# A change to a kernel

A Trainium2 kernel in Tile for eight cores. Each change is traced through the code before it is run; then its result is given, and at the end why.

## The inputs

From the reference program:

~~~python
kernel_name = 'mk_xattn_ffn_d2_seqx_r8_5345d4'
~~~

The reference program's inputs, by name, type and shape, before any split over the cores:

~~~text
x: bfloat16 [128, 64, 128]
ctx_1024: bfloat16 [128, 64, 128]
L0_xattn_wq: bfloat16 [128, 128]
L0_xattn_wk: bfloat16 [128, 128]
L0_xattn_wv: bfloat16 [128, 128]
L0_xattn_wo: bfloat16 [128, 128]
L0_ffn_w1: bfloat16 [512, 128]
L0_ffn_b1: bfloat16 [512]
L0_ffn_w2: bfloat16 [128, 512]
L0_ffn_b2: bfloat16 [128]
L1_xattn_ln1_g: bfloat16 [128]
L1_xattn_ln1_b: bfloat16 [128]
L1_xattn_ln2_g: bfloat16 [128]
L1_xattn_ln2_b: bfloat16 [128]
L1_xattn_Wq: bfloat16 [128, 1024]
L1_xattn_Wkv: bfloat16 [128, 2048]
L1_xattn_Wo: bfloat16 [1024, 128]
L1_ffn_Wg: bfloat16 [128, 8]
L1_ffn_bg: bfloat16 [8]
L1_ffn_W1: bfloat16 [8, 128, 512]
L1_ffn_b1: bfloat16 [8, 512]
L1_ffn_W2: bfloat16 [8, 512, 128]
L1_ffn_b2: bfloat16 [8, 128]
~~~

## The kernel

This version passes the check below.

~~~python
import numpy as np
import ml_dtypes
import concourse.bass as bass
import concourse.tile as tile
from concourse import mybir
BF = mybir.dt.bfloat16
F32 = mybir.dt.float32
F16 = mybir.dt.float16
AF = mybir.ActivationFunctionType
ALU = mybir.AluOpType
AX = mybir.AxisListType
EPS = 1e-5
RZ_MIN, RZ_MAX = 1e-20, 1e20
def input_shard_spec():
    s = ("core_a", "core_b", "hbm")
    return {"x": (s, None, None), "ctx_1024": (s, None, None)}
def _consts():
    L = 64
    t = np.arange(L)
    F = np.zeros((L, L))
    Fs = np.zeros((L, L))
    I1 = np.zeros((L, L))
    I2 = np.zeros((L, L))
    rows = [("re", f) for f in range(33)] + [("im", f) for f in range(1, 32)]
    for r, (kind, f) in enumerate(rows):
        th = 2 * np.pi * f * t / L
        re, im = np.cos(th), -np.sin(th)
        if f in (0, 32):
            im = np.zeros(L)
        cf = (1.0 if f in (0, 32) else 2.0) / L
        F[:, r] = re if kind == "re" else im
        Fs[:, r] = im if kind == "re" else re
        I1[r] = cf * np.cos(th)
        sgn = 1.0 if kind == "re" else -1.0
        I2[r] = -cf * sgn * (-np.sin(th))
    bd = lambda m: np.kron(np.eye(2), m)
    ident = np.eye(128)
    bm = np.kron(np.eye(16), np.ones((8, 8)))
    sel = np.zeros((128, 8))
    sel[np.arange(128), np.arange(128) % 8] = 1.0
    perm = [(2 * h2 + hp) * 8 + d for hp in range(2) for d in range(8) for h2 in range(8)]
    c16 = np.concatenate([bd(F), bd(Fs), bd(I1), bd(I2), ident], axis=1).astype(np.float16)
    cb = np.concatenate([ident, bm[:, perm], ident[:, perm]], axis=1).astype(ml_dtypes.bfloat16)
    return c16, cb, sel.astype(np.float32)
def kernel(tc, ins, outs):
    nc = tc.nc
    out = outs[0]
    NT, GT = 8, 4
    x, ctx = ins["x"], ins["ctx_1024"]
    c16_np, cb_np, sel_np = _consts()
    c16_d = nc.inline_tensor(c16_np, name="c16_const")
    cb_d = nc.inline_tensor(cb_np, name="cb_const")
    sel_d = nc.inline_tensor(sel_np, name="sel_const")
    from contextlib import ExitStack, nullcontext
    st = ExitStack()
    cp = st.enter_context(tc.sbuf_pool(name="const", bufs=1))
    ps = st.enter_context(tc.psum_pool(name="ps", bufs=2))
    psb = st.enter_context(tc.psum_pool(name="psb", bufs=1))
    wk = st.enter_context(tc.sbuf_pool(name="work", bufs=2))
    wk2 = st.enter_context(tc.sbuf_pool(name="work2", bufs=1))
    wkh = st.enter_context(tc.sbuf_pool(name="workh", bufs=4))
    wkb = st.enter_context(tc.sbuf_pool(name="workb", bufs=3))
    wk1 = st.enter_context(tc.sbuf_pool(name="work1", bufs=1))
    V, A, G, T, S = nc.vector, nc.scalar, nc.gpsimd, nc.tensor, nc.sync
    def mm(g, name="mm", shape=None, dt=F32):
        return ps.tile(shape or [128, 512], dt, tag="mm%d" % g, name=name)
    def big(g, name):
        return psb.tile([128, 1024], F32, tag="big%d" % g, name=name)
    def wt(g, shape, dt, nm):
        return wk.tile(shape, dt, tag="%s_%d" % (nm, g), name=nm)
    def wt2(g, shape, dt, nm):
        return wk2.tile(shape, dt, tag="%s_%d" % (nm, g), name=nm)
    def f2k(g, shape, nm, dt=F32):
        return wkh.tile(shape, dt, tag="f2k%d" % g, name=nm)
    def b4k(g, shape, nm):
        return wkb.tile(shape, BF, tag="b4k%d" % g, name=nm)
    def b8k(g, k, shape, nm):
        return wk1.tile(shape, BF, tag="b8k%d%d" % (g, k), name=nm)
    X = cp.tile([128, NT, 128], BF, name="X")
    C = cp.tile([128, NT, 128], BF, name="C")
    xt = x[:, :, :].rearrange("(i c) l d -> (c l) i d", c=2)
    ct = ctx[:, :, :].rearrange("(i c) l d -> (c l) i d", c=2)
    c16 = cp.tile([128, 640], F16, name="c16")
    cb = cp.tile([128, 384], BF, name="cb")
    S.dma_start(X[:, 0:4], xt[:, 0:4])
    A.dma_start(C[:, 0:4], ct[:, 0:4])
    S.dma_start(c16[:], c16_d[:, :])
    A.dma_start(cb[:], cb_d[:, :])
    def load(name, shape, ap, eng=S, dt=BF):
        t = cp.tile(shape, dt, name=name)
        eng.dma_start(t[:], ap)
        return t
    wq = load("wq", [128, 128], ins["L0_xattn_wq"][:, :])
    wkk = load("wkk", [128, 128], ins["L0_xattn_wk"][:, :], A)
    S.dma_start(X[:, 4:8], xt[:, 4:8])
    A.dma_start(C[:, 4:8], ct[:, 4:8])
    wv = load("wv", [128, 128], ins["L0_xattn_wv"][:, :])
    wo = load("wo", [128, 128], ins["L0_xattn_wo"][:, :])
    sel = load("sel", [128, 8], sel_d[:, :], dt=F32)
    F2, Fbd = c16[:, 0:256], c16[:, 0:128]
    I1, I2, id16 = c16[:, 256:384], c16[:, 384:512], c16[:, 512:640]
    ident, bmask, identP = cb[:, 0:128], cb[:, 128:256], cb[:, 256:384]
    rowp = cp.tile([36, 128], BF, name="rowp")
    for k, nm in enumerate(["ln1_g", "ln1_b", "ln2_g", "ln2_b"]):
        S.dma_start(rowp[32 + k : 33 + k, :], ins["L1_xattn_" + nm][:].unsqueeze(0))
    S.dma_start(rowp[0:32, :], ins["L1_ffn_b1"][:, :].rearrange("e (c f) -> (e c) f", f=128))
    w1 = load("w1", [128, 4, 128], ins["L0_ffn_w1"][:, :].rearrange("(c p) d -> p c d", p=128))
    w2 = load("w2", [128, 512], ins["L0_ffn_w2"][:, :])
    b1m = cp.tile([8, 4, 512], BF, name="b1m")
    G.memset(b1m[:], 0.0)
    for i in range(4):
        for k in (i, 4 + i):
            S.dma_start(b1m[k : k + 1, i], ins["L0_ffn_b1"][:].unsqueeze(0))
    b2f = load("b2f", [128, 128], ins["L0_ffn_b2"][:].partition_broadcast(128))
    wall = b8k(1, 1, [128, 4096], "wall")
    Wq, Wkv = wall[:, 0:1024], wall[:, 1024:3072]
    Wo = wall[:, 3072:4096].rearrange("p (c d) -> p c d", c=8)
    S.dma_start(Wq, ins["L1_xattn_Wq"][:, :])
    S.dma_start(Wkv, ins["L1_xattn_Wkv"][:, :])
    S.dma_start(Wo, ins["L1_xattn_Wo"][:, :].rearrange("(c p) d -> p c d", p=128))
    Wg = load("Wg", [128, 8], ins["L1_ffn_Wg"][:, :])
    bg = load("bg", [128, 8], ins["L1_ffn_bg"][:].partition_broadcast(128))
    b2m = cp.tile([32, 4, 128], BF, name="b2m")
    G.memset(b2m[:], 0.0)
    for i in range(4):
        S.dma_start(b2m[8 * i : 8 * i + 8, i], ins["L1_ffn_b2"][:, :])
    W1 = cp.tile([128, 8, 512], BF, name="W1")
    W2 = cp.tile([128, 8, 4, 128], BF, name="W2")
    for e in range(0, 8, 4):
        S.dma_start(W1[:, e : e + 4], ins["L1_ffn_W1"][e : e + 4, :, :].rearrange("e d f -> d e f"))
        S.dma_start(W2[:, e : e + 4], ins["L1_ffn_W2"][e : e + 4, :, :].rearrange("e (c p) d -> p e c d", p=128))
    ones = cp.tile([128, 128], F32, name="ones")
    V.memset(ones[:], 1.0)
    nhalf = cp.tile([128, 8], F32, name="nhalf")
    V.memset(nhalf[:], -0.5)
    m1536 = cp.tile([128, 1], F32, name="m1536")
    V.memset(m1536[:], -1536.0)
    def rpow(out_ap, in_ap, n):
        return G.tensor_tensor(out=out_ap, in0=in_ap, in1=nhalf[:, :n], op=ALU.pow)
    XR = cp.tile([128, NT, 128], F32, name="XR")
    X3 = cp.tile([128, NT, 128], F32, name="X3")
    kvT = cp.tile([128, 16, 2, 64], BF, name="kvT")
    kva = cp.tile([128, 16, 132], BF, name="kva")
    V.memset(kva[:, :, 128:129], 1.0)
    vecs = cp.tile([128, 36], F32, name="vecs")
    def prep_vecs(g):
        pv = mm(g, "pv", [128, 36], BF)
        T.transpose(pv[:], rowp[:], ident[0:36, 0:36])
        V.tensor_copy(vecs[:], pv[:])
    b1e = vecs[:, 0:32]
    lnv = [vecs[:, 32 + k : 33 + k] for k in range(4)]
    def quant_w(g, w, nm):
        s = wt(g, [128, 1], F32, "ws" + nm)
        wa = wt2(g, [128, 512], BF, "ctxT")
        A.activation(wa[:], w, AF.Abs, accum_out=s[:])
        p = mm(g, "pw" + nm, [128, 1])
        T.matmul(p[:], ones[:], s[:], start=True, stop=True)
        mean = cp.tile([128, 1], F32, name="mw" + nm)
        V.tensor_scalar(mean[:], p[:], 1.0 / 65536.0, 1e-5, op0=ALU.mult, op1=ALU.max)
        sc = wt(g, [128, 1], F32, "sc" + nm)
        V.reciprocal(sc[:], mean[:])
        t1 = f2k(g, [128, 512], "wt1")
        V.tensor_scalar(t1[:], w, sc[:], -1.0, op0=ALU.mult, op1=ALU.max)
        q = wt2(g, [128, 512], F16, "cf")
        V.tensor_scalar(q[:], t1[:], 1.0, 1536.0, op0=ALU.min, op1=ALU.add)
        p2 = mm(g, "pwt", None, F16)
        for c in range(4):
            T.transpose(p2[:, c * 128 : (c + 1) * 128], q[:, c * 128 : (c + 1) * 128], id16)
        qT = cp.tile([128, 512], BF, name="qT" + nm)
        A.activation(qT[:], p2[:], AF.Identity, bias=m1536[:])
        return qT, mean
    AB = cp.tile([128, 2, 16, 128], BF, name="AB")
    Ah, Bh = AB[:, 0], AB[:, 1]
    def prep_heads(g):
        WT = [b4k(g, [128, 8, 128], "WT%d" % k) for k in range(3)]
        for k, src in enumerate([Wq, Wkv[:, 0:1024], Wkv[:, 1024:2048]]):
            p = mm(g, "pT", [128, 1024], BF)
            for c in range(8):
                T.transpose(p[:, c * 128 : (c + 1) * 128], src[:, c * 128 : (c + 1) * 128], ident)
            A.activation(WT[k][:].rearrange("p c d -> p (c d)"), p[:], AF.Copy)
        for k in range(4):
            r, c0 = (k % 2) * 64, (k // 2) * 4
            p = big(g, "pA")
            for j in range(4):
                c = c0 + j
                T.matmul(p[:, j * 128 : (j + 1) * 128], WT[0][r : r + 64, c], WT[1][r : r + 64, c], start=True, stop=True)
                T.matmul(p[:, 512 + j * 128 : 640 + j * 128], WT[2][r : r + 64, c], Wo[r : r + 64, c], start=True, stop=True)
            dst = AB[:].rearrange("p x (c two) d -> p two x c d", two=2)[:, k % 2, :, c0 : c0 + 4]
            A.activation(dst, p[:].rearrange("p (x c d) -> p x c d", x=2, c=4), AF.Copy)
    def stats(g, src, dst_mv, n):
        st6 = wt(g, [128, n, 6], F32, "st6")
        for j in range(n):
            V.bn_stats(st6[:, j], src[:, j])
            V.bn_aggr(dst_mv[:, j], st6[:, j])
    qw = {}
    def prep(g):
        if g == 0:
            qw[1] = quant_w(g, w1[:].rearrange("p c d -> p (c d)"), "1")
            qw[2] = quant_w(g, w2[:], "2")
        else:
            prep_heads(g)
    def l0_attn(g):
        t0 = g * GT
        sl = slice(t0, t0 + GT)
        mv = wt(g, [128, 8, 2], F32, "mv8")
        stats(g, X[:, sl], mv[:, 0:4], 4)
        stats(g, C[:, sl], mv[:, 4:8], 4)
        rr = wt(g, [128, 8], F32, "rr8")
        V.tensor_scalar(rr[:], mv[:, :, 1], EPS, None, op0=ALU.add)
        rpow(rr[:], rr[:], 8)
        pcf = mm(g, "pcf")
        pct = mm(g, "pct")
        for j in range(4):
            T.matmul(pcf[:, j * 128 : (j + 1) * 128], C[:, t0 + j], Fbd, start=True, stop=True)
        for j in range(4):
            T.matmul(pct[:, j * 128 : (j + 1) * 128], C[:, t0 + j], ident, start=True, stop=True)
        cf = wt2(g, [128, 512], BF, "cf")
        A.activation(cf[:], pcf[:], AF.Copy)
        ctxT = wt2(g, [128, 512], BF, "ctxT")
        A.activation(ctxT[:], pct[:], AF.Copy)
        pk = mm(g, "pk")
        for j in range(4):
            T.matmul(pk[:, j * 128 : (j + 1) * 128], cf[:, j * 128 : (j + 1) * 128], wkk[:], start=True, stop=True)
        kf = f2k(g, [128, 4, 128], "kf")
        A.activation(kf[:].rearrange("p i d -> p (i d)"), pk[:], AF.Copy)
        px = big(g, "px")
        for j in range(4):
            xn = wt(g, [128, 128], F16, "xn")
            V.tensor_scalar(xn[:], X[:, t0 + j], mv[:, j, 0:1], rr[:, j : j + 1], op0=ALU.subtract, op1=ALU.mult)
            T.matmul(px[:, j * 256 : (j + 1) * 256], xn[:], F2, start=True, stop=True)
        xf = wt2(g, [128, 1024], F16, "xf")
        A.activation(xf[:], px[:], AF.Copy)
        pq = big(g, "pq")
        for k in range(8):
            T.matmul(pq[:, k * 128 : (k + 1) * 128], xf[:, k * 128 : (k + 1) * 128], wq[:], start=True, stop=True)
        pr = wt2(g, [128, 4, 2, 128], BF, "pr")
        V.tensor_tensor(
            pr[:], pq[:].rearrange("p (u a c) -> p u a c", u=4, a=2),
            kf[:].unsqueeze(2).to_broadcast([128, 4, 2, 128]), op=ALU.mult,
        )
        pc = mm(g, "corr")
        for j in range(4):
            T.matmul(pc[:, j * 128 : (j + 1) * 128], pr[:, j, 0], I1, start=True, stop=False)
            T.matmul(pc[:, j * 128 : (j + 1) * 128], pr[:, j, 1], I2, start=False, stop=True)
        pcn = mm(g, "pcn", None, BF)
        for j in range(4):
            cn = wt(g, [128, 128], BF, "cn")
            G.tensor_scalar(cn[:], C[:, t0 + j], mv[:, 4 + j, 0:1], rr[:, 4 + j : 5 + j], op0=ALU.subtract, op1=ALU.mult)
            T.transpose(pcn[:, j * 128 : (j + 1) * 128], cn[:], ident)
        A.activation(
            kvT[:, 8 * g : 8 * g + 8, 0], pcn[:].rearrange("p (b l) -> p b l", l=64), AF.Identity, scale=lnv[0], bias=lnv[1]
        )
        pvt = mm(g, "pvt")
        T.matmul(pvt[:], wv[:], ctxT[:], start=True, stop=True)
        VT = wt2(g, [128, 4, 128], BF, "VT")
        A.activation(VT[:].rearrange("p i d -> p (i d)"), pvt[:], AF.Copy)
        prep(g)
        pcv = pc[:].rearrange("p (b l) -> p b l", l=64)
        mx = wt(g, [128, 8, 8], F32, "mx")
        for b in range(8):
            V.max(mx[:, b], pcv[:, b])
        dd = f2k(g, [128, 8, 64], "dd")
        V.tensor_tensor(dd[:], pcv, mx[:, :, 0:1].to_broadcast([128, 8, 64]), op=ALU.subtract)
        E = wt2(g, [128, 8, 64], BF, "E0")
        A.activation(E[:], dd[:], AF.Exp)
        mk = wt2(g, [128, 8, 64], BF, "mk")
        V.tensor_tensor(mk[:], pcv, mx[:, :, 3:4].to_broadcast([128, 8, 64]), op=ALU.is_ge)
        V.tensor_tensor(mk[:], mk[:], E[:], op=ALU.mult)
        w8 = wt(g, [128, 8, 8], F32, "w8")
        V.tensor_reduce(w8[:], mk[:].rearrange("p b (a s) -> p b s a", s=8), axis=AX.X, op=ALU.add)
        z = wt(g, [128, 8], F32, "z")
        V.tensor_reduce(z[:], w8[:], axis=AX.X, op=ALU.add)
        V.reciprocal(z[:], z[:])
        wn = wt(g, [128, 8, 2, 8], F32, "wn")
        for k in range(2):
            V.tensor_tensor(wn[:, :, k], w8[:], z[:].unsqueeze(2).to_broadcast([128, 8, 8]), op=ALU.mult)
        wnf = wn[:].rearrange("p b k s -> p b (k s)")
        Tm = wt(g, [128, 8, 8], F32, "Tm")
        V.tensor_scalar(Tm[:], wnf[:, :, 0:8], sel[:, 0:1], None, op0=ALU.mult)
        for d0 in range(1, 8):
            V.scalar_tensor_tensor(Tm[:], wnf[:, :, 8 - d0 : 16 - d0], sel[:, d0 : d0 + 1], Tm[:], op0=ALU.mult, op1=ALU.add)
        Tb = b4k(g, [128, 8, 16, 8], "Tb")
        G.tensor_copy(Tb[:, 0:4], Tm[:, 0:4].unsqueeze(2).to_broadcast([128, 4, 16, 8]))
        A.activation(Tb[:, 4:8], Tm[:, 4:8].unsqueeze(2).to_broadcast([128, 4, 16, 8]), AF.Copy)
        pm = big(g, "pm")
        for b in range(8):
            T.matmul(pm[:, b * 128 : (b + 1) * 128], Tb[:, b].rearrange("p h d -> p (h d)"), identP, start=True, stop=True)
        Mb = wt2(g, [128, 8, 128], BF, "Mb")
        V.tensor_tensor(
            Mb[:], pm[:].rearrange("p (b d) -> p b d", b=8),
            bmask.unsqueeze(1).to_broadcast([128, 8, 128]), op=ALU.mult,
        )
        po = mm(g, "pov")
        for b in range(8):
            for hp in range(2):
                T.matmul(
                    po[hp * 64 : hp * 64 + 64, b * 64 : b * 64 + 64],
                    VT[:, b // 2, (b % 2) * 64 : (b % 2) * 64 + 64], Mb[:, b, hp * 64 : hp * 64 + 64],
                    start=True, stop=True,
                )
        ot = wt2(g, [128, 4, 128], BF, "cf")
        A.activation(ot[:].rearrange("p i d -> p (i d)"), po[:], AF.Copy)
        py = mm(g, "py")
        for j in range(4):
            T.matmul(py[:, j * 128 : (j + 1) * 128], ot[:, j], wo[:], start=True, stop=True)
        V.tensor_tensor(XR[:, sl], py[:].rearrange("p (i d) -> p i d", i=4), X[:, sl], op=ALU.add)
    def dbl_ln_scale(g, mv):
        a = wt(g, [128, 4], F32, "dla")
        V.tensor_scalar(a[:], mv[:, :, 1], EPS, EPS, op0=ALU.add, op1=ALU.mult)
        V.tensor_tensor(a[:], a[:], mv[:, :, 1], op=ALU.add)
        r = wt(g, [128, 4], F32, "dlr")
        return r, rpow(r[:], a[:], 4)
    def ffn(g):
        (w1T, mw1), (w2T, mw2) = qw[1], qw[2]
        t0 = g * GT
        sl = slice(t0, t0 + GT)
        mv = wt(g, [128, 4, 2], F32, "mv4")
        stats(g, XR[:, sl], mv, 4)
        XC = f2k(g, [128, 4, 128], "XC")
        nm = wt(g, [128, 4], F32, "nm")
        V.tensor_scalar(nm[:], mv[:, :, 0], -1.0, None, op0=ALU.mult)
        for j in range(4):
            if j % 2 == 0:
                A.activation(XC[:, j], XR[:, t0 + j], AF.Identity, bias=nm[:, j : j + 1])
            else:
                V.tensor_scalar(XC[:, j], XR[:, t0 + j], nm[:, j : j + 1], None, op0=ALU.add)
        r1, pow1 = dbl_ln_scale(g, mv)
        am = wt(g, [128, 4], F32, "am")
        V.tensor_reduce(am[:], XC[:], axis=AX.X, op=ALU.max, apply_absolute_value=True)
        V.tensor_tensor(am[:], am[:], r1[:], op=ALU.mult)
        V.tensor_scalar(am[:], am[:], 1e-5, 1.0 / 127.0, op0=ALU.max, op1=ALU.mult)
        ral = wt(g, [128, 2, 4], F32, "ral")
        al = wt(g, [128, 2, 4], F32, "al")
        V.tensor_copy(al[:, 0], am[:])
        V.tensor_scalar(al[:, 1], am[:], mw1[:], None, op0=ALU.mult)
        V.reciprocal(ral[:], al[:])
        qs = wt(g, [128, 4], F32, "qs")
        V.tensor_tensor(qs[:], ral[:, 0], r1[:], op=ALU.mult)
        hl = wt(g, [128, 8], BF, "hl")
        V.tensor_copy(hl[:, 0:4], ral[:, 1])
        V.tensor_tensor(hl[:, 4:8], ral[:, 1], hl[:, 0:4], op=ALU.subtract)
        pal = mm(g, "pal", [8, 128], BF)
        T.transpose(pal[:], hl[:], ident)
        alT = wt(g, [8, 128], BF, "alT")
        V.tensor_copy(alT[:], pal[:])
        pq = mm(g, "pq1", None, F16)
        for j in range(4):
            q = wt(g, [128, 128], F16, "q1")
            V.tensor_scalar(q[:], XC[:, j], qs[:, j : j + 1], 1536.0, op0=ALU.mult, op1=ALU.add)
            T.transpose(pq[:, j * 128 : (j + 1) * 128], q[:], id16)
        qT = wt2(g, [128, 512], BF, "ctxT")
        V.tensor_scalar(qT[:], pq[:], -1536.0, None, op0=ALU.add)
        with tc.issue_after(pow1.ins):
            G.tensor_tensor(XR[:, sl], XR[:, sl], b2f[:].unsqueeze(1).to_broadcast([128, 4, 128]), op=ALU.add)
        for hf in range(2):
            ssq = wt(g, [128, 2], F32, "ssq")
            ah = wt(g, [128, 2], F32, "ah")
            pb = big(g, "ph")
            hs = []
            for u in range(2):
                j = 2 * hf + u
                ph = pb[:, u * 512 : u * 512 + 512]
                T.matmul(ph, qT[:, j * 128 : (j + 1) * 128], w1T[:], start=True, stop=False)
                T.matmul(ph, alT[:], b1m[:, j], start=False, stop=True)
                h = f2k(g, [128, 512], "h")
                A.activation(h[:], ph, AF.Gelu, scale=al[:, 1, j : j + 1])
                V.tensor_reduce(ah[:, u : u + 1], h[:], axis=AX.X, op=ALU.max, apply_absolute_value=True)
                sq = wt2(g, [128, 1024], BF, "pr")
                A.activation(sq[:, 0:512], h[:], AF.Square, accum_out=ssq[:, u : u + 1])
                hs.append(h)
            V.tensor_scalar(ssq[:], ssq[:], 1.0 / 512.0, EPS, op0=ALU.mult, op1=ALU.add)
            rh = wt(g, [128, 2], F32, "rh")
            rpow(rh[:], ssq[:], 2)
            V.tensor_tensor(ah[:], ah[:], rh[:], op=ALU.mult)
            V.tensor_scalar(ah[:], ah[:], 1e-5, 1.0 / 127.0, op0=ALU.max, op1=ALU.mult)
            q2s = wt(g, [128, 2], F32, "q2s")
            V.reciprocal(q2s[:], ah[:])
            V.tensor_tensor(q2s[:], q2s[:], rh[:], op=ALU.mult)
            V.tensor_scalar(ah[:], ah[:], mw2[:], None, op0=ALU.mult)
            for u in range(2):
                j = 2 * hf + u
                q2 = wt(g, [128, 512], F16, "q2")
                V.tensor_scalar(q2[:], hs[u][:], q2s[:, u : u + 1], 1536.0, op0=ALU.mult, op1=ALU.add)
                pq2 = mm(g, "pq2", None, F16)
                for c in range(4):
                    T.transpose(pq2[:, c * 128 : (c + 1) * 128], q2[:, c * 128 : (c + 1) * 128], id16)
                q2T = wt(g, [128, 512], BF, "q2T")
                if u == 0:
                    V.tensor_scalar(q2T[:], pq2[:], -1536.0, None, op0=ALU.add)
                else:
                    A.activation(q2T[:], pq2[:], AF.Identity, bias=m1536[:])
                py = mm(g, "py2", [128, 128])
                for c in range(4):
                    T.matmul(
                        py[:], q2T[:, c * 128 : (c + 1) * 128], w2T[:, c * 128 : (c + 1) * 128], start=(c == 0), stop=(c == 3)
                    )
                V.scalar_tensor_tensor(XR[:, t0 + j], py[:], ah[:, u : u + 1], XR[:, t0 + j], op0=ALU.mult, op1=ALU.add)
    rz = cp.tile([128, 16, 8], F32, name="rz")
    lTs, Gts, UTs = {}, {}, {}
    def attn_pre(g, behind=None):
        t0 = g * GT
        sl = slice(t0, t0 + GT)
        mv = wt(g, [128, 4, 2], F32, "mv4")
        stats(g, XR[:, sl], mv, 4)
        r2, _ = dbl_ln_scale(g, mv)
        pl = mm(g, "pl", None, BF)
        for j in range(4):
            ln = wt(g, [128, 128], BF, "ln")
            V.tensor_scalar(ln[:], XR[:, t0 + j], mv[:, j, 0:1], r2[:, j : j + 1], op0=ALU.subtract, op1=ALU.mult)
            with tc.issue_after(behind.ins) if behind is not None else nullcontext():
                T.transpose(pl[:, j * 128 : (j + 1) * 128], ln[:], ident)
        lT = wt2(g, [128, 512], BF, "lT")
        V.tensor_scalar(lT[:], pl[:], lnv[2], lnv[3], op0=ALU.mult, op1=ALU.add)
        G.tensor_copy(kvT[:, 8 * g : 8 * g + 8, 1], lT[:].rearrange("p (b l) -> p b l", l=64))
        lTs[g] = lT
        Gts[g] = [b8k(g, k, [128, 8, 512], "Gt") for k in range(2)]
    def g_chunk(g, h2):
        if g == 0 and h2 % 2 == 1:
            for u in range(2):
                pg = mm(0, "pg1")
                T.matmul(pg[:], Ah[:, 2 * h2 + u], lTs[g][:], start=True, stop=True)
                V.tensor_copy(Gts[g][h2 // 4][:, 2 * (h2 % 4) + u], pg[:])
            return
        pg = big(h2 % 2 if g else 0, "pg")
        for u in range(2):
            T.matmul(pg[:, u * 512 : (u + 1) * 512], Ah[:, 2 * h2 + u], lTs[g][:], start=True, stop=True)
        dst = Gts[g][h2 // 4][:, 2 * (h2 % 4) : 2 * (h2 % 4) + 2].rearrange("p h l -> p (h l)")
        A.activation(dst, pg[:], AF.Copy)
    def attn_kv(g, b4):
        pkv = mm(g, "pkv", None, BF)
        b0 = 8 * g + b4 * 4
        for b in range(4):
            T.transpose(pkv[:, b * 128 : (b + 1) * 128], kvT[:, b0 + b].rearrange("p a l -> p (a l)"), ident)
        V.tensor_copy(kva[:, b0 : b0 + 4, 0:128], pkv[:].rearrange("p (b d) -> p b d", b=4))
    def attn_batch(g, lb):
        bb = 8 * g + lb
        j, b = lb // 2, lb % 2
        t = g * GT + j
        if b == 0:
            UTs[t] = b4k(g, [128, 16, 2, 64], "UT")
        UT = UTs[t]
        kb = kvT[:, bb].rearrange("p a l -> p (a l)")
        early = g == 0 and lb < 3
        pS = big(0 if early else lb % 2, "pS")
        for k in range(2):
            T.matmul(pS[:, k * 512 : (k + 1) * 512], kb, Gts[g][k][:, :, lb * 64 : lb * 64 + 64], start=True, stop=True)
        E = wt(g, [128, 1024], BF, "E")
        A.activation(E[:], pS[:], AF.Exp, scale=0.125)
        for k in range(8):
            T.matmul(pS[:, k : k + 1], E[:, k * 128 : (k + 1) * 128], kva[:, bb, 128:129], start=True, stop=True)
        V.reciprocal(rz[:, bb], pS[:, 0:8])
        Un = wt(g, [128, 8, 128], BF, "Un")
        for k0 in (0, 4):
            pu = mm(0, "pu")
            for k in range(4):
                T.matmul(
                    pu[:, k * 128 : (k + 1) * 128], E[:, (k0 + k) * 128 : (k0 + k + 1) * 128], kva[:, bb, 0:128],
                    start=True, stop=True,
                )
            V.tensor_tensor(
                Un[:, k0 : k0 + 4], pu[:].rearrange("p (k d) -> p k d", k=4),
                rz[:, bb, k0 : k0 + 4].unsqueeze(2).to_broadcast([128, 4, 128]), op=ALU.mult,
            )
        pt = mm(0 if early else 1, "pt", [128, 1024], BF)
        for k in range(8):
            last = T.transpose(pt[:, k * 128 : (k + 1) * 128], Un[:, k], ident)
        ptv = pt[:].rearrange("p (h q) -> p h q", q=64)
        if b == 0:
            V.tensor_copy(UT[:, :, b], ptv)
        else:
            A.activation(UT[:, :, b], ptv, AF.Copy)
        if b == 1:
            attn_out(g, t, UT, 0 if early else 1)
        return last
    def attn_out(g, t, UT, tag):
        po = mm(tag, "po", [128, 128])
        for h in range(16):
            T.matmul(po[:], UT[:, h].rearrange("p b q -> p (b q)"), Bh[:, h], start=(h == 0), stop=(h == 15))
        V.tensor_tensor(X3[:, t], po[:], XR[:, t], op=ALU.add)
    def attn_flag():
        lo = f2k(0, [128, 128], "lo")
        rzf = rz[:].rearrange("p b k -> p (b k)")
        V.tensor_scalar(lo[:], rzf, RZ_MIN, None, op0=ALU.is_ge)
        cnt = wt(0, [128, 1], F32, "cnt")
        V.scalar_tensor_tensor(lo[:], rzf, RZ_MAX, lo[:], op0=ALU.is_le, op1=ALU.mult, accum_out=cnt[:])
        pf = mm(0, "pf", [1, 1])
        T.matmul(pf[:], cnt[:], ones[:, 0:1], start=True, stop=True)
        flag = wt(0, [1, 1], mybir.dt.int32, "flag")
        V.tensor_scalar(flag[:], pf[:], 128.0 * 128.0 - 0.5, None, op0=ALU.is_lt)
        return nc.values_load(flag[0:1, 0:1], min_val=0, max_val=1)
    def attn_safe(g):
        for j in range(4):
            UT = b4k(g, [128, 16, 2, 64], "UT")
            for b in range(2):
                lb = 2 * j + b
                bb = 8 * g + lb
                kb = kvT[:, bb].rearrange("p a l -> p (a l)")
                Gc = wt(g, [128, 8, 128], BF, "Un")
                for k in range(2):
                    V.tensor_copy(
                        Gc[:, 4 * k : 4 * k + 4].rearrange("p k (u q) -> p (k u) q", u=2), Gts[g][k][:, :, lb * 64 : lb * 64 + 64]
                    )
                pS = big(g, "pS")
                pSv = pS[:].rearrange("p (k l) -> p k l", k=8)
                for k in range(8):
                    T.matmul(pSv[:, k], Gc[:, k], kb, start=True, stop=True)
                m = wt(g, [128, 2, 8], F32, "smax")
                V.tensor_reduce(m[:, 0], pSv, axis=AX.X, op=ALU.max)
                Ef = wt(g, [128, 8, 128], BF, "E")
                ds = f2k(g, [128, 4, 128], "ds")
                for k0 in (0, 4):
                    ks = slice(k0, k0 + 4)
                    V.tensor_tensor(ds[:], pSv[:, ks], m[:, 0, ks].unsqueeze(2).to_broadcast([128, 4, 128]), op=ALU.subtract)
                    A.activation(ds[:], ds[:], AF.Exp, scale=0.125)
                    V.tensor_reduce(m[:, 1, ks], ds[:], axis=AX.X, op=ALU.add)
                    V.reciprocal(m[:, 1, ks], m[:, 1, ks])
                    V.tensor_tensor(Ef[:, ks], ds[:], m[:, 1, ks].unsqueeze(2).to_broadcast([128, 4, 128]), op=ALU.mult)
                pt = mm(g, "pt", [128, 1024], BF)
                for k in range(8):
                    T.transpose(pt[:, k * 128 : (k + 1) * 128], Ef[:, k], ident)
                E = wt(g, [128, 8, 128], BF, "Un")
                V.tensor_copy(E[:].rearrange("p k q -> p (k q)"), pt[:])
                pu = big(g, "pu")
                for k in range(2):
                    T.matmul(pu[:, k * 512 : (k + 1) * 512], kva[:, bb, 0:128], E[:, 4 * k : 4 * k + 4], start=True, stop=True)
                A.activation(UT[:, :, b], pu[:].rearrange("p (h q) -> p h q", q=64), AF.Copy)
            attn_out(g, g * GT + j, UT, g)
    xTs = [cp.tile([128, 512], BF, name="xT%d" % g) for g in range(2)]
    cws = [cp.tile([128, 4, 8], F32, name="cw%d" % g) for g in range(2)]
    def gate(g):
        t0 = g * GT
        sl = slice(t0, t0 + GT)
        mv = wt(g, [128, 4, 2], F32, "mv4")
        stats(g, X3[:, sl], mv, 4)
        r3 = wt(g, [128, 4], F32, "r3")
        V.tensor_scalar(r3[:], mv[:, :, 1], EPS, None, op0=ALU.add)
        rpow(r3[:], r3[:], 4)
        yield
        pl = mm(g, "pl3", None, BF)
        for j in range(4):
            xn = wt(g, [128, 128], BF, "ln")
            V.tensor_scalar(xn[:], X3[:, t0 + j], mv[:, j, 0:1], r3[:, j : j + 1], op0=ALU.subtract, op1=ALU.mult)
            T.transpose(pl[:, j * 128 : (j + 1) * 128], xn[:], ident)
        xT = xTs[g]
        V.tensor_copy(xT[:], pl[:])
        yield
        pgt = mm(g, "pgt", [128, 4, 8])
        for j in range(4):
            T.matmul(pgt[:, j], xT[:, j * 128 : (j + 1) * 128], Wg[:], start=True, stop=True)
        lg = wt(g, [128, 4, 8], F32, "lg")
        V.tensor_tensor(lg[:], pgt[:], bg[:].unsqueeze(1).to_broadcast([128, 4, 8]), op=ALU.add)
        m8 = wt(g, [128, 4, 8], F32, "m8")
        for j in range(4):
            V.max(m8[:, j], lg[:, j])
        ex = wt(g, [128, 4, 8], F32, "ex")
        V.tensor_tensor(ex[:], lg[:], m8[:, :, 0:1].to_broadcast([128, 4, 8]), op=ALU.subtract)
        A.activation(ex[:], ex[:], AF.Exp)
        mk = wt(g, [128, 4, 8], F32, "mk3")
        V.tensor_tensor(mk[:], lg[:], m8[:, :, 1:2].to_broadcast([128, 4, 8]), op=ALU.is_ge)
        zz = wt(g, [128, 2, 4], F32, "zz")
        V.tensor_reduce(zz[:, 0], ex[:], axis=AX.X, op=ALU.add)
        V.tensor_tensor(ex[:], ex[:], mk[:], op=ALU.mult)
        V.tensor_reduce(zz[:, 1], ex[:], axis=AX.X, op=ALU.add)
        V.scalar_tensor_tensor(zz[:, 0], zz[:, 0], 1e-8, zz[:, 1], op0=ALU.mult, op1=ALU.add)
        V.reciprocal(zz[:, 0], zz[:, 0])
        cw = cws[g]
        V.tensor_tensor(cw[:], ex[:], zz[:, 0].unsqueeze(2).to_broadcast([128, 4, 8]), op=ALU.mult)
        cwb = wt(g, [128, 32], BF, "cwb")
        V.tensor_copy(cwb[:], cw[:].rearrange("p j e -> p (j e)"))
        yield
        pct = mm(g, "pct", [32, 128], BF)
        T.transpose(pct[:], cwb[:], ident)
        cT = wt(g, [32, 128], BF, "cT")
        V.tensor_copy(cT[:], pct[:])
        yield
        pb = mm(g, "pb")
        for j in range(4):
            T.matmul(pb[:, j * 128 : (j + 1) * 128], cT[:], b2m[:, j], start=True, stop=True)
        V.tensor_tensor(X3[:, sl], pb[:].rearrange("p (j d) -> p j d", j=4), X3[:, sl], op=ALU.add)
    def moe(g):
        mine = mines[g]
        xT, cw = xTs[g], cws[g]
        t0 = g * GT
        for e in range(8):
            hT = b4k(g, [128, 4, 512], "hT")
            for c2 in range(2):
                ph = big(c2, "phm")
                for u in range(2):
                    c = 2 * c2 + u
                    T.matmul(ph[:, u * 512 : (u + 1) * 512], W1[:, e, c * 128 : (c + 1) * 128], xT[:], start=True, stop=True)
                    A.activation(
                        hT[:, c], ph[:, u * 512 : (u + 1) * 512], AF.Gelu_apprx_tanh, bias=b1e[:, e * 4 + c : e * 4 + c + 1]
                    )
            for j in range(4):
                if j == 0:
                    py4 = mm(g, "pym")
                py = py4[:, j * 128 : (j + 1) * 128]
                for c in range(4):
                    T.matmul(py, hT[:, c, j * 128 : (j + 1) * 128], W2[:, e, c], start=(c == 0), stop=(c == 3))
                dst = mine[:, j] if e == 7 else X3[:, t0 + j]
                V.scalar_tensor_tensor(dst, py, cw[:, j, e : e + 1], X3[:, t0 + j], op0=ALU.mult, op1=ALU.add)
    mines = [cp.tile([128, GT, 128], BF, name="mine%d" % g) for g in range(2)]
    def send(g):
        mine = mines[g]
        every = b8k(g, 0, [128, 8, GT * 128], "every")
        with tc.collective(replica_groups=[list(range(8))], shared_outs=[every[:]], sems=1) as cc:
            (recv,) = cc.sems
            cc.remote_dma_broadcast_einops(
                every[:], mine[:].rearrange("p i d -> p (i d)"), remote_sem=recv, repeat="R p f -> S p R f"
            )
            cc.wait_inc(recv, 16, acquire=[every[:]])
        ev = every[:].rearrange("p r (i d) -> p r i d", d=128)
        for k in range(8):
            (S if k % 2 == 0 else A).dma_start(ov[:, k, g * GT : (g + 1) * GT], ev[:, k])
    ov = out[:, :, :].rearrange("(r i c) l d -> (c l) r i d", r=8, c=2)
    prep_vecs(0)
    l0_attn(0)
    ffn(0)
    l0_attn(1)
    attn_pre(0)
    for b4 in range(2):
        attn_kv(0, b4)
    for h2 in range(8):
        g_chunk(0, h2)
    ffn(1)
    for lb in range(3):
        last = attn_batch(0, lb)
    attn_pre(1, last)
    for b4 in range(2):
        attn_kv(1, b4)
    for lb in range(3, 8):
        attn_batch(0, lb)
        for h2 in ((0, 1), (2, 3), (4, 5), (6,), (7,))[lb - 3]:
            g_chunk(1, h2)
    steps = gate(0)
    for lb in range(8):
        attn_batch(1, lb)
        if lb in (0, 2, 3, 5, 6):
            next(steps, None)
    for _ in gate(1):
        pass
    moe(0)
    with tc.If(attn_flag() > 0):
        for g in range(2):
            attn_safe(g)
            for _ in gate(g):
                pass
        moe(0)
    send(0)
    moe(1)
    send(1)
    st.close()
~~~

## The check

Each version is built for the chip and then run in the instruction-level simulator with its race detector on. The run must end, and the outputs must be finite and agree with the reference within bounds. A version can fail by a data race, a semaphore race, a deadlock, NaN or inf, wrong values, a read of memory that it has not written, or a refusal by the build. The simulator fills memory that was never written with NaN and refuses most reads of bytes that still belong to an earlier tile. Tile gives a tile its slot at its first write; tiles of one tag take their slots in the order in which the code first writes them, while other ready work may be reordered; a deadlock over slots is found when the kernel is built. The race detector takes semaphore waits and drains, with what follows from them, as order. Queue order serves between TensorE's matmuls and transposes, except in the row-tile case below; on another engine it does not order a compute instruction's write after an earlier compute instruction's read, whatever the distance. It also counts as data races, when nothing orders them, two engines on one PSUM bank and 32-partition quadrant, reads included; two matmuls from different row tiles of one tiling mode into one bank and quadrant; and two Pool instructions in which different Q7 cores both read or both write the same 16 partitions, the cores being counted from each operand's start partition. A wait on an engine's compute instruction covers its earlier compute instructions. Most reads of SBUF or PSUM bytes last written under another tensor's name are refused, padding included.

## Change 1, to the kernel above

~~~diff
--- before.py
+++ after.py
@@ -254,7 +254,6 @@
         T.matmul(pvt[:], wv[:], ctxT[:], start=True, stop=True)
         VT = wt2(g, [128, 4, 128], BF, "VT")
         A.activation(VT[:].rearrange("p i d -> p (i d)"), pvt[:], AF.Copy)
-        prep(g)
         pcv = pc[:].rearrange("p (b l) -> p b l", l=64)
         mx = wt(g, [128, 8, 8], F32, "mx")
         for b in range(8):
@@ -279,6 +278,7 @@
         V.tensor_scalar(Tm[:], wnf[:, :, 0:8], sel[:, 0:1], None, op0=ALU.mult)
         for d0 in range(1, 8):
             V.scalar_tensor_tensor(Tm[:], wnf[:, :, 8 - d0 : 16 - d0], sel[:, d0 : d0 + 1], Tm[:], op0=ALU.mult, op1=ALU.add)
+        prep(g)
         Tb = b4k(g, [128, 8, 16, 8], "Tb")
         G.tensor_copy(Tb[:, 0:4], Tm[:, 0:4].unsqueeze(2).to_broadcast([128, 4, 16, 8]))
         A.activation(Tb[:, 4:8], Tm[:, 4:8].unsqueeze(2).to_broadcast([128, 4, 16, 8]), AF.Copy)
@@ -440,7 +440,7 @@
             UTs[t] = b4k(g, [128, 16, 2, 64], "UT")
         UT = UTs[t]
         kb = kvT[:, bb].rearrange("p a l -> p (a l)")
-        early = g == 0 and lb < 3
+        early = g == 0 and lb < 2
         pS = big(0 if early else lb % 2, "pS")
         for k in range(2):
             T.matmul(pS[:, k * 512 : (k + 1) * 512], kb, Gts[g][k][:, :, lb * 64 : lb * 64 + 64], start=True, stop=True)
@@ -623,14 +623,14 @@
     for h2 in range(8):
         g_chunk(0, h2)
     ffn(1)
-    for lb in range(3):
-        last = attn_batch(0, lb)
+    last = attn_batch(0, 0)
     attn_pre(1, last)
+    attn_batch(0, 1)
     for b4 in range(2):
         attn_kv(1, b4)
-    for lb in range(3, 8):
+    for lb in range(2, 8):
         attn_batch(0, lb)
-        for h2 in ((0, 1), (2, 3), (4, 5), (6,), (7,))[lb - 3]:
+        for h2 in ((0, 1), (2, 3), (4,), (5,), (6,), (7,))[lb - 2]:
             g_chunk(1, h2)
     steps = gate(0)
     for lb in range(8):
@@ -639,8 +639,9 @@
             next(steps, None)
     for _ in gate(1):
         pass
+    bad = attn_flag()
     moe(0)
-    with tc.If(attn_flag() > 0):
+    with tc.If(bad > 0):
         for g in range(2):
             attn_safe(g)
             for _ in gate(g):
~~~

### Trace

**1. The diff in order.**
- Hunk 1 removes `prep(g)` after the `VT` activation in `l0_attn`.
- Hunk 2 puts `prep(g)` after the `Tm` loop and before `Tb`. Tags touched include `mm{g}`, `big1`, `ctxT`, `cf`, `f2k0`, `b4k1`, `ws*`, `sc*`.
- Hunk 3 changes `early` to `lb < 2`, which decides `pS` in `big*` and `pt`/`po` in `mm*`.
- Hunk 4 reorders the driver to batch(0,0), `attn_pre(1, last)`, batch(0,1), `attn_kv(1, ·)`, batches 2 to 7, with `g_chunk(1, ·)` redistributed.
- Hunks 5 and 6 run `attn_flag()` before `moe(0)` and keep its value in `bad` for `tc.If`.

**2. Does the moved `prep(0)` upset the `mm0` slots?** The tag has two buffers. First writes now run pcf, pct, pk, corr, pcn, pvt, pw1, pwt, pw2, pwt, pov, py. The corr tile `pc` is read by `V.max(mx[:, b], pcv[:, b])`, by the subtract into `dd`, and by the `is_ge` into `mk`. All three readers now stand in front of `prep`. Formerly corr stayed live across pw1 to pwt. Now pw1 needs a slot that corr, pcn or pvt releases, and none of those readers needs anything from `prep`: `dd` needs `mx`, and the `is_ge` into `mk` needs `mx`. No wait leads back to a later tile.

**3. The single-buffer tags in `prep(0)`.** `ctxT` goes ctxT, wa, wa, then `qT` in `ffn`. The only reader of the first tile is `T.matmul(pvt[:], wv[:], ctxT[:]...)`, which precedes `prep` on both sides of the change. `cf` goes cf, q, q, ot: the first is read by the pk matmuls, each q by its transposes, and `ot` is written after `po`, behind `prep`. The first-write order of these tags is unchanged.

`f2k0` (four buffers) becomes kf, dd, wt1, wt1 instead of kf, wt1, wt1, dd. Four tiles fit four slots, and `kf` and `dd` finish independently of `prep`. Shapes stay at 2 KiB per partition, so no space grows.

**4. `prep(1)`: does `Tb` meet the `WT` tiles?** `b4k1` has three buffers. `prep_heads` writes WT0, WT1, WT2, then `Tb` asks for a fourth tile. `Tb` therefore waits for a WT release, which follows the sixteen pairs of matmuls into `pA`. Those matmuls need `WT`, `Wo`, and `big1`. `big1` order is px, pq, pA four times, pm. `pq` is read by the `pr` multiply, long before. `pm` needs `Tb`, but the `pA` tiles do not need `pm`. The chain is one-way: WT, pA, AB copy, Tb, pm.

In `mm1` the three `pT` tiles come after corr has been read, and each is freed by its ScalarE copy.

The `pA` tiles alternate `r = 0` and `r = 64`, which are different row tiles. The Trainium skill's PSUM page says that different row tiles into one bank collide unless synchronised. Here each next `pA` is a new tile in the one `big1` slot, so its first write waits for the `A.activation(dst, p[:]...)` that reads the previous one, which itself waited for those matmuls. The same release stands between the last `pA` and `pm`.

**5. Are the products of `prep` written before use?** `qw[1]` and `qw[2]` are set inside `l0_attn(0)`, and `ffn(0)` reads them afterwards. `AB` is written inside `l0_attn(1)`; `g_chunk(0, ·)` first reads `Ah` later in the driver. `vecs` comes from `prep_vecs(0)`, outside `prep`. `wall` (`b8k11`) is last read in `prep(1)`, and `Gts[1][1]` first writes that slot in a later `g_chunk`. All names still have their writer ahead.

**6. `early` at `lb = 2`.** `pS = big(0 if early else lb % 2, "pS")`: with `lb = 2` both forms give `big0`. `pt` moves from `mm0` to `mm1`. `b = 0`, so `attn_out` is not called and `UTs[1]` is created. At `lb = 3` nothing changes: `big1`, `mm1`. At `lb = 1`, `early` still holds, so `pS` is `big0`, `pt` and `po` are `mm0`. Sizes are the same: 1024 bf16 is 2 KiB, one bank. PSUM stays at 2+2+2+2 banks.

**7. `attn_pre(1, last)` between batches 0 and 1.** `last` is the eighth transpose of batch 0, and the block adds an edge from each `pl` transpose to it on TensorE. Does batch 0 depend on anything in `attn_pre(1)`? It reads `kvT[:, 0]`, `Gts[0]`, `kva[:, 0]`, all produced by `attn_pre(0)`, `attn_kv(0, ·)` and `g_chunk(0, ·)`. Its PSUM is `big0` and `mm0`, whereas `pl` is in `mm1`. The edge closes no cycle.

`attn_pre(1)` reads `XR[:, 4:8]`, which `ffn(1)` finished earlier in code. It writes `kvT[:, 8:16, 1]`, disjoint from batch 1's `kvT[:, 1]`. Then `mm1` goes pl, pkv, pkv, batch 2's pt, batch 3's pt, po. Each is emptied by VectorE or ScalarE without needing a later `mm1` tile. `attn_kv(1, ·)` still follows both the l0 write and the Pool copy of its `kvT` half.

**8. Does the new loop cover every chunk?** Index `lb - 2` runs 0 to 5 over six tuples: lb 2 gives 0,1; lb 3 gives 2,3; lb 4 gives 4; lb 5 gives 5; lb 6 gives 6; lb 7 gives 7. Eight chunks, each once, before batch(1,0) reads `Gts[1]`. They need `lTs[1]`, set in step 7.

Slots on the first trip: batch 2 holds `big0` until its `pS[:, 0:8]` reciprocal, then `g_chunk(1,0)` takes `big0`, and `g_chunk(1,1)` takes `big1`, left by `ffn(1)`. Middle trip: batch 4 on `big0`, chunk 4 on `big0`. Last: batch 7 on `big1`, chunk 7 on `big1`. Each releases through its own reads. `Gts[0]` is not rewritten; its slots belong to other tags, `b8k00` and `b8k01`.

**9. Is `rz` complete when the flag is taken earlier?** `rz` is written only by `V.reciprocal(rz[:, bb], pS[:, 0:8])` for bb 0 to 15, all above `bad = attn_flag()`. `moe(0)` neither reads nor writes `rz`, so the flag has the same value. `lo` in `f2k0`, `cnt`, and `pf` in `mm0` are consumed without anything from `moe(0)`; `pym` in `mm0` follows them.

**10. Does `bad` survive `moe(0)`?** `attn_flag` returns the result of `nc.values_load`, and `flag` has its own tag with no second tile. `moe(0)` emits matmuls, activations and VectorE ops and no register arithmetic. Lowering of `values_load` is not printed; the printed lines show nothing that rewrites those registers before the branch.

Inside the If, `attn_safe` rewrites X3, `gate` reruns and `moe(0)` rewrites `mines[0]`, as placed earlier. `moe(0)` before the branch still precedes these writes, so X3 ordering is unaltered.

**11. Weighing.** Every moved block keeps its producers ahead and its slot chains one-way. The riskiest new access is the branch on `bad` across `moe(0)`, closed by `bad = attn_flag()` standing after the last batch and by the absence of any register write in `moe`. Next is `Tb` behind `WT`, closed by `pm` depending on `Tb` and never the reverse. The forecast is a pass, with a small remainder for how the loaded value is kept.

Verdict before the run: it passes the check (chance of passing: 90 in 100).

### Result

The version passed the check.

## Why change 1 passed

A near version deadlocked:

~~~text
concourse.bass_interp.DeadlockException: Deadlock detected!
Tile WT2_713 (needed by I-743, InstActivation from kernel.py::180) is waiting for a slot of tag 'b4k1' of pool 'workb' (bufs=3); all of that tag's slots are held by Tb_708, WT0_711, WT1_712.
Tile pA_754 (needed by I-755, InstMatmult from kernel.py::186) is waiting for a slot of tag 'big1' of pool 'psb' (bufs=1); all of that tag's slots are held by pA_744.
If the tiles on a line above must be live at the same time, raise bufs= for their tag or give some of them another tag.
Core 0, ins I-746, InstMatmult from kernel.py::187 deadlocked waiting for instruction I-743, InstActivation from kernel.py::180 to complete in instruction I-746
[cut]
~~~

From that version to this one:

~~~diff
--- before.py
+++ after.py
@@ -279,8 +279,8 @@
         for d0 in range(1, 8):
             V.scalar_tensor_tensor(Tm[:], wnf[:, :, 8 - d0 : 16 - d0], sel[:, d0 : d0 + 1], Tm[:], op0=ALU.mult, op1=ALU.add)
+        prep(g)
         Tb = b4k(g, [128, 8, 16, 8], "Tb")
         G.tensor_copy(Tb[:, 0:4], Tm[:, 0:4].unsqueeze(2).to_broadcast([128, 4, 16, 8]))
         A.activation(Tb[:, 4:8], Tm[:, 4:8].unsqueeze(2).to_broadcast([128, 4, 16, 8]), AF.Copy)
-        prep(g)
         pm = big(g, "pm")
         for b in range(8):
~~~

The order most easily broken is that of `Tb` and `prep(1)`. Both draw on tag `b4k1`, which has three slots, and `prep_heads` alone needs all three for `WT0`, `WT1` and `WT2`.

In this version `prep(g)` stands before `Tb = b4k(g, [128, 8, 16, 8], "Tb")`. The three `WT` tiles take the slots, the four `pA` tiles pass through `big1`, and their matmuls release the `WT` tiles. Only then are `Tb` and `pm` written. Each wait points to earlier work.

The near version wrote `Tb` first, then ran `prep(g)`, then `pm`. Its message shows the cycle. WT2_713 waits for a slot while Tb_708, WT0_711 and WT1_712 hold all three. pA_744 holds the single `big1` slot, and its matmul I-746 waits for I-743, which writes `WT2`. `Tb` is released only after the `pm` matmuls, and `pm` takes `big1` only after the `pA` tiles.

The deciding rule is the stated one that tiles of one tag are first written in code order, together with `bufs=3` and `bufs=1` in the code. The original kernel was protected alike: its `prep(g)` also preceded `Tb`.

On a chip. No chip run of this version is shown, and a pass in the simulator leaves that open.

The trace in hindsight. Step 4 decided it: with the `WT` tiles first, the chain WT, `pA`, `Tb`, `pm` runs one way.

Step 1 is false in "Hunks 5 and 6": the diff has five hunks, and the fifth holds both `bad = attn_flag()` and the changed `tc.If`. Nothing later rests on that count.

Step 7 is false in "all produced by": `kvT[:, 0]` half 0 comes from the ScalarE write in `l0_attn(0)`, and column 128 of `kva` from `V.memset`. Both still precede batch 0.

Step 11 is false in "closed by `pm` depending on `Tb` and never the reverse": that dependency also stands in the near version, which deadlocked. What closes it is `prep(g)` before `Tb`. The step also ranks the branch on `bad` above this.

Step 10 rests on the left-out lowering of `values_load`. The pass settles that it builds and simulates; whether the fallback arm was taken is not shown.

To carry over. When a block that needs every slot of a tag is moved past another tile of that tag, check whether that tile's last reader waits for a PSUM slot that the block itself must use first.
